# Routing of the second half of the batches through the wide transposed-logits path, with the shared-expert and expert-start schedule reordered around it

A Trainium2 kernel in raw Bass, reviewed for correctness before it was run.

## The reference

~~~python
import numpy as np
import jax
import jax.numpy as jnp
def _softmax(x, axis=-1):
    return jax.nn.softmax(x, axis=axis)
def _gelu(x):
    return jax.nn.gelu(x, approximate=True)
def _silu(x):
    return jax.nn.silu(x)
def _sigmoid(x):
    return jax.nn.sigmoid(x)
def _layernorm(x, axis=-1, eps=1e-05):
    m = jnp.mean(x, axis=axis, keepdims=True)
    v = jnp.var(x, axis=axis, keepdims=True)
    return (x - m) / jnp.sqrt(v + eps)
def _scatter_add(tgt, idx, src, axis=0):
    return tgt.at[idx].add(src)
def _segment_sum(src, seg, n):
    return jax.ops.segment_sum(src, seg, n)
kernel_name = 'mk_seq_preln_d1_jaxref_r8_56d71a'
def setup_inputs(seed: int=0):
    np.random.seed(seed)
    _w = jnp.asarray
    def _L0_attn_setup():
        import math
        import jax, jax.numpy as jnp
        import numpy as np
        B, T, H = (2, 256, 128)
        NH, WINDOW = (16, 32)
        HD = H // NH
        key = jax.random.key(seed)
        ks = jax.random.split(key, 4)
        x = jax.random.normal(ks[0], (B, T, H), dtype=jnp.float32)
        W_qkv = jax.random.normal(ks[1], (H, 3 * H), dtype=jnp.float32) * (1.0 / math.sqrt(H))
        b_qkv = jnp.zeros((3 * H,), dtype=jnp.float32)
        W_out = jax.random.normal(ks[2], (H, H), dtype=jnp.float32) * (1.0 / math.sqrt(H))
        b_out = jnp.zeros((H,), dtype=jnp.float32)
        return {'x': x, 'W_qkv': W_qkv, 'b_qkv': b_qkv, 'W_out': W_out, 'b_out': b_out}
    _L0_attn_in = _L0_attn_setup()
    def _L0_ffn_setup():
        import jax, jax.numpy as jnp
        import numpy as np
        DIM = 128
        HID = 512
        E = 8
        TOPK = 2
        ALPHA = 2.0
        B, T = (1, 256)
        DOWN_SCALE = 0.01
        key = jax.random.key(seed)
        ks = jax.random.split(key, 8)
        s = 1.0 / np.sqrt(DIM)
        sh = 1.0 / np.sqrt(HID)
        return {'x': jax.random.normal(ks[0], (B, T, DIM), jnp.float32), 'w_router': jax.random.uniform(ks[1], (DIM, E), jnp.float32, -s, s), 'w_up': jax.random.uniform(ks[2], (E - 1, DIM, HID), jnp.float32, -s, s), 'w_gate': jax.random.uniform(ks[3], (E - 1, DIM, HID), jnp.float32, -s, s), 'w_down': jax.random.normal(ks[4], (E - 1, HID, DIM), jnp.float32) * DOWN_SCALE, 'ws_up': jax.random.uniform(ks[5], (DIM, HID), jnp.float32, -s, s), 'ws_gate': jax.random.uniform(ks[6], (DIM, HID), jnp.float32, -s, s), 'ws_down': jax.random.normal(ks[7], (HID, DIM), jnp.float32) * DOWN_SCALE}
    _L0_ffn_in = _L0_ffn_setup()
    _d = {'L0_attn_x': _L0_attn_in['x'], 'L0_attn_W_qkv': _L0_attn_in['W_qkv'], 'L0_attn_b_qkv': _L0_attn_in['b_qkv'], 'L0_attn_W_out': _L0_attn_in['W_out'], 'L0_attn_b_out': _L0_attn_in['b_out'], 'L0_ffn_w_router': _L0_ffn_in['w_router'], 'L0_ffn_w_up': _L0_ffn_in['w_up'], 'L0_ffn_w_gate': _L0_ffn_in['w_gate'], 'L0_ffn_w_down': _L0_ffn_in['w_down'], 'L0_ffn_ws_up': _L0_ffn_in['ws_up'], 'L0_ffn_ws_gate': _L0_ffn_in['ws_gate'], 'L0_ffn_ws_down': _L0_ffn_in['ws_down']}
    _x0 = _d['L0_attn_x']
    _d['L0_attn_x'] = jax.random.normal(jax.random.fold_in(jax.random.key(seed), 1), (8, 512, 128), dtype=_x0.dtype)
    del _x0
    return _d
def reference(L0_attn_x, L0_attn_W_qkv, L0_attn_b_qkv, L0_attn_W_out, L0_attn_b_out, L0_ffn_w_router, L0_ffn_w_up, L0_ffn_w_gate, L0_ffn_w_down, L0_ffn_ws_up, L0_ffn_ws_gate, L0_ffn_ws_down):
    def _L0_attn_ref(x, W_qkv, b_qkv, W_out, b_out):
        import math
        import jax, jax.numpy as jnp
        import numpy as np
        B, T, H = (2, 256, 128)
        NH, WINDOW = (16, 32)
        HD = H // NH
        b, t, h = x.shape
        qkv = x @ W_qkv + b_qkv
        qkv = qkv.reshape(b, t, 3, NH, HD)
        qkv = jnp.transpose(qkv, (2, 0, 3, 1, 4))
        q, k, v = (qkv[0], qkv[1], qkv[2])
        scores = jnp.einsum('bnid,bnjd->bnij', q, k) / math.sqrt(HD)
        idx = jnp.arange(t)
        diff = idx[:, None] - idx[None, :]
        mask = (diff < 0) | (diff >= WINDOW)
        scores = jnp.where(mask[None, None], -jnp.inf, scores)
        attn = jax.nn.softmax(scores, axis=-1)
        out = jnp.einsum('bnij,bnjd->bnid', attn, v)
        out = jnp.transpose(out, (0, 2, 1, 3)).reshape(b, t, h)
        return out @ W_out + b_out
    def _L0_ffn_ref(x, w_router, w_up, w_gate, w_down, ws_up, ws_gate, ws_down):
        import jax, jax.numpy as jnp
        import numpy as np
        DIM = 128
        HID = 512
        E = 8
        TOPK = 2
        ALPHA = 2.0
        B, T = (1, 256)
        DOWN_SCALE = 0.01
        logits = x @ w_router
        probs = jax.nn.softmax(logits.astype(jnp.float32), axis=-1).astype(logits.dtype)
        topk_vals, topk_idx = jax.lax.top_k(probs, TOPK)
        up = jnp.einsum('btd,edh->ebth', x, w_up)
        gate = jax.nn.silu(jnp.einsum('btd,edh->ebth', x, w_gate))
        exp_out = jnp.einsum('ebth,ehd->ebtd', up * gate, w_down)
        out = jnp.zeros_like(x)
        eids = jnp.arange(E - 1)
        for i in range(TOPK - 1):
            idx_i = topk_idx[..., i]
            sel = (idx_i[None, :, :] == eids[:, None, None]).astype(x.dtype)
            gathered = jnp.einsum('ebt,ebtd->btd', sel, exp_out)
            out = out + ALPHA * topk_vals[..., i:i + 1] * gathered
        shared = x @ ws_up * jax.nn.silu(x @ ws_gate) @ ws_down
        return out + shared
    x = L0_attn_x
    x = x + _L0_attn_ref(_layernorm(x, axis=-1), L0_attn_W_qkv, L0_attn_b_qkv, L0_attn_W_out, L0_attn_b_out)
    x = x + _L0_ffn_ref(_layernorm(x, axis=-1), L0_ffn_w_router, L0_ffn_w_up, L0_ffn_w_gate, L0_ffn_w_down, L0_ffn_ws_up, L0_ffn_ws_gate, L0_ffn_ws_down)
    return x
_drawn_inputs = setup_inputs
def setup_inputs(seed=0):
    import zlib
    import numpy as np
    out = dict(_drawn_inputs(seed))
    spreads = {'L0_attn_b_qkv': (0.0, 0.1), 'L0_attn_b_out': (0.0, 0.1)}
    factors = {'L0_ffn_w_router': 3.015,
     'L0_ffn_w_up': 2.869,
     'L0_ffn_w_gate': 2.977,
     'L0_ffn_w_down': 2.875}
    for name, (base, spread) in spreads.items():
        noise = np.random.default_rng([zlib.crc32(name.encode()), seed]).standard_normal(out[name].shape)
        drawn = base * np.exp(spread * noise) if base else spread * noise
        out[name] = jnp.asarray(drawn.astype(out[name].dtype))
    for name, factor in factors.items():
        out[name] = (out[name] * factor).astype(out[name].dtype)
    return out
~~~

## The kernel before

This version passed the check below.

Parts that the change does not touch are left out, as marked.

~~~python
import itertools
import math
from contextlib import ExitStack
import concourse.bass as bass
from concourse import mybir
def windowed_attention_top1_moe_kernel(
    nc, x, w_qkv, b_qkv, w_out, b_out, w_router, w_up, w_gate, w_down, ws_up, ws_gate, ws_down, out
):
    f32, f32r, bf16 = mybir.dt.float32, mybir.dt.float32r, mybir.dt.bfloat16
    i32, u32 = mybir.dt.int32, mybir.dt.uint32
    ALU = mybir.AluOpType
    ACT = mybir.ActivationFunctionType
    AX = mybir.AxisListType
    B, T, D = x.shape
    P = 128
    NH, HD, WIN = 16, 8, 32
    BLK = 32
    NJ = P // BLK
    KEYS = 2 * BLK
    HPG = BLK // HD
    NG = NH // HPG
    TPB = T // P
    NT = B * TPB
    TPP = 2
    PPB = TPB // TPP
    NP = B * PPB
    HALVES = 2
    GPH = NG // HALVES
    HPB = TPP * HPG
    E = w_router.shape[1]
    NE = E - 1
    HID = w_up.shape[2]
    NC = HID // P
    SHARED = NE
    MT = (NT * P - NE) // P + NE
    TO_TILE = 1.5 * 2.0**23 * P
    GATE, TOKEN = D, D + 1
    ROW = D + 4
    LATE = 2
    WARM = 128
    FILL = 10
    PADS = 4
    RING = 4
    NOBODY = 2 * NT * P
    ALPHA, EPS = 2.0, 1e-5
    MASKED = -1e30
    SCALE = 1.0 / math.sqrt(HD)
    VW = HD + 1
    ctx = ExitStack()
    with ctx:
        place = {}
        def sb(name, shape, dt=f32):
            place[name] = nc.sbuf_base
            return ctx.enter_context(nc.sbuf_tensor(name, shape, dt))
        def sb_over(old, name, shape, dt=f32):
            return nc.alloc_sbuf_tensor_at(name, shape, dt, offset=place[old])
        def sem(name):
            return ctx.enter_context(nc.semaphore(name))
# ... lines 59 to 101 left out
        V = sb("V", [P, 2, TPB, NH, VW])
# ... lines 103 to 105 left out
        PT = sb("PT", [P, HALVES, GPH * HPB * KEYS])
        rden = sb("rden", [P, TPP, NH])
        On = sb("On", [P, TPP, D])
        OT = sb("OT", [P, TPP, D])
# ... lines 110 to 152 left out
        VD = (VD_even, VD_odd)
        K = sb_over("logit_d", "K", [P, T])
        sorted_rows = nc.dram_tensor("sorted_rows", [MT * P, 2 * ROW], f32, kind="Internal").ap()
        sorted_halves = sorted_rows.rearrange("t (a r) -> (t a) r", a=2)
        psS = ctx.enter_context(nc.psum_tensor("psS", [P, 2, 1024], f32))
        psG = psS[:, :, :].rearrange("p a (g c) -> p (a g) c", c=512)
        psO = ctx.enter_context(nc.psum_tensor("psO", [P, 2, 512], f32))
        psA = ctx.enter_context(nc.psum_tensor("psA", [P, 512], f32))
        psB = ctx.enter_context(nc.psum_tensor("psB", [P, 512], f32))
        OPC = 256
        LOGITS = 512 - NT // 2 * E
        x_in = [sem(f"x_in{b}") for b in range(B)]
        wqkv_in, bqkv_in = sem("wqkv_in"), sem("bqkv_in")
        wout_in, bout_in = sem("wout_in"), sem("bout_in")
        filled, consts_ready, bv_wide_ready = sem("filled"), sem("consts_ready"), sem("bv_wide_ready")
        bias_mm, bias_ready = sem("bias_mm"), sem("bias_ready")
        bqk_mm, bqk_ready = sem("bqk_mm"), sem("bqk_ready")
        by_dim_ready, wqk_ready = sem("by_dim_ready"), sem("wqk_ready")
        zeros_ready, head_of_ready, bk_of_ready = sem("zeros_ready"), sem("head_of_ready"), sem("bk_of_ready")
        v_ones_ready, VD_even_zero, VD_odd_zero = sem("v_ones_ready"), sem("VD_even_zero"), sem("VD_odd_zero")
# ... lines 173 to 184 left out
        exp_done, pt_done, pv_done = sem("exp_done"), sem("pt_done"), sem("pv_done")
        rden_done, on_done, ot_done = sem("rden_done"), sem("on_done"), sem("ot_done")
        op_done, proj_ready = sem("op_done"), sem("proj_ready")
        xb_done, res_done, st2_done = sem("xb_done"), sem("res_done"), sem("st2_done")
        wr_in, shared_in, experts_in = sem("wr_in"), [sem(f"shared_in{n}") for n in range(3)], [
            sem(f"experts_in{n}") for n in range(3)
        ]
        pads_written, pad_ready, rows_turned = sem("pads_written"), sem("pad_ready"), sem("rows_turned")
        xn2T_ready, logits_done = sem("xn2T_ready"), sem("logits_done")
        wide_logits_done, logitsT_ready, first_logits_done = (
            sem("wide_logits_done"), sem("logitsT_ready"), sem("first_logits_done"),
        )
        logit_d_ready, logit_e_ready = sem("logit_d_ready"), sem("logit_e_ready")
        chosen_ready, counted, gates_ready, pos_ready = (
            sem("chosen_ready"), sem("counted"), sem("gates_ready"), sem("pos_ready"),
        )
        tile_at_ready = sem("tile_at_ready")
        weights_split, rstd_ready = sem("weights_split"), sem("rstd_ready")
        rows_by_pool, rows_by_act, rows_by_dve = sem("rows_by_pool"), sem("rows_by_act"), sem("rows_by_dve")
        ln2_step, norm2_ready, first_hi_ready, first_lo_ready = (
            sem("ln2_step"), sem("norm2_ready"), sem("first_hi_ready"), sem("first_lo_ready"),
# ... lines 206 to 227 left out
        def _(sp):
            for b in range(B):
                sp.dma_start(x_all[:, b * TPB : (b + 1) * TPB, :], x_rows[:, b * TPB : (b + 1) * TPB, :]).then_inc(
                    x_in[b], 16
                )
            sp.dma_start(wr_sb[:, 0:E], w_router).then_inc(wr_in, 16)
            sp.dma_start(up_sb[:, SHARED, :], ws_up).then_inc(shared_in[0], 16)
            sp.dma_start(gate_sb[:, SHARED, :], ws_gate).then_inc(shared_in[1], 16)
# ... lines 236 to 238 left out
            def spread_values(n):
# ... lines 240 to 242 left out
                else:
                    sp.wait_ge(v_ready, n)
                if n == 1:
                    sp.wait_ge(VD_odd_zero, 1)
# ... lines 247 to 278 left out
            for e in range(NE):
                load_down(e)
            def load(i, r, wait=True):
                if wait:
                    sp.wait_ge(xT_ready, i - (RING - 1))
                for a in range(NJ):
                    w = slice(a * BLK, (a + 1) * BLK)
                    sp.dma_start(
                        xs[w, r, :, :], sorted_rows[i * P : (i + 1) * P, w].rearrange("(b p) d -> p b d", p=BLK)
                    ).then_inc(xs_in[r], 16)
            def load_base(i, r, wait=True):
                if wait:
                    sp.wait_ge(y_ready, i - (RING - 1))
                    sp.wait_ge(written[r], 16 * (i // RING))
                sp.dma_start(base[:, r, :], sorted_rows[i * P : (i + 1) * P, ROW:]).then_inc(base_in[r], 16)
            sp.wait_ge(x_scattered, 16 * NT)
            for i in range(RING):
                load(i, i, wait=False)
            sp.wait_ge(base_scattered, 16 * LATE * TPB)
            for i in range(RING):
                load_base(i, i, wait=False)
            for i in range(RING, 2 * RING - 1):
                load(i, i % RING)
            for i in range(RING, MT):
                if i + RING - 1 < MT:
                    load(i + RING - 1, (i + RING - 1) % RING)
                load_base(i, i % RING)
        @block.gpsimd
        def _(pool):
            made = [0]
            def make(ins):
                made[0] += 1
                ins.then_inc(filled, 1)
                pool.wait_ge(filled, made[0])
            make(pool.memset(wr_sb[:, E:], 0.0))
            make(pool.memset(ones_h[:, :], 1.0))
# ... lines 315 to 389 left out
            def normalise(n):
                pool.wait_ge(norm1_ready, 1 if n == 1 else 2 if n < 4 else 3)
                pool.wait_ge(xt_done, n)
                for k in range(TPB):
# ... lines 394 to 404 left out
            def residual(p):
                pool.wait_ge(proj_ready, p + 1)
                pool.wait_ge(xb_done, p // PPB + 1)
                xp = x_all[:, p * TPP : (p + 1) * TPP, :]
                pool.tensor_tensor(xp, xp, proj[:, :, :], ALU.add).then_inc(res_done, 1)
            gate_flat = gate_sb[:, :, :].rearrange("p e h -> p (e h)")
            up_flat = up_sb[:, :, :].rearrange("p e h -> p (e h)")
# ... lines 412 to 420 left out
            def split(n, low):
                e = (SHARED, *range(NE), SHARED, *range(NE))[n]
                is_gate = n < E
                if e == SHARED:
                    pool.wait_ge(shared_in[1 if is_gate else 0], 16)
                else:
                    pool.wait_ge(experts_in[1 if is_gate else 0], 16 if is_gate else 16 * NE)
                hi, whole, lo = (gate_hi, gate_flat, gate_lo) if is_gate else (up_hi, up_flat, up_lo)
                if low:
# ... lines 430 to 451 left out
            def first_parts():
                pool.wait_ge(xn2T_ready, 1)
                pool.wait_ge(pv_done, (B - 1) * TPB + 1)
                pool.tensor_copy(xn2T_hi[:, 0:T], xn2T[:, 0:T]).then_inc(first_hi_ready, 1)
# ... lines 456 to 466 left out
            EARLY, SPLITS = 5 * PPB, PPB
# ... lines 468 to 532 left out
            def scatter_half(g, half, done):
# ... lines 534 to 537 left out
                ).then_inc(done, 16)
            pool.wait_ge(pads_written, 16 * -(-MT // PADS))
            pool.wait_ge(gates_ready, 1)
            pool.wait_ge(pos_ready, 1)
# ... lines 542 to 562 left out
            for r in range(RING):
                pool.wait_ge(written[r], 16 * ((MT - 1 - r) // RING + 1))
        @block.scalar
        def _(act):
# ... lines 567 to 569 left out
            act.dma_start(bout_sb[:, :], b_out.rearrange("(a n) -> a n", a=1)).then_inc(bout_in, 16)
            act.wait_ge(filled, after["ones"])
            nc.scalar.activation(first_exp[:, :], ones[:, 0:1], ACT.Exp)
            act.wait_ge(filled, after["ident"])
            in_dims = "p (t g h d) -> p t g d h"
            nc.scalar.copy(
# ... lines 576 to 579 left out
            for t in range(2):
# ... lines 581 to 583 left out
                ).then_inc(wqk_ready, 1)
            act.dma_start(gate_sb[:, 0:NE, :], w_gate.rearrange("e p h -> p e h")).then_inc(experts_in[1], 16)
            def normalise_first():
                act.wait_ge(shift_ready, 1)
# ... lines 588 to 592 left out
            def evict_xnT(n, first=False):
                act.wait_ge(xt_done, n + 1)
                if not first:
                    act.wait_ge(v_done, n)
                    act.wait_ge(k_done, n)
                nc.scalar.copy(xnT[:, :], psA[:, :]).then_inc(xnT_ready, 1)
            def evict_q(n, odd, first=False):
                act.wait_ge(q_done, n + 1)
# ... lines 601 to 619 left out
            def evict_v(n, odd):
                act.wait_ge(v_done, n + 1)
                if n >= 2:
                    act.wait_ge(v_in[odd], 16 * 2 * NJ * (n // 2))
                nc.scalar.copy(
                    V[:, odd, :, :, 0:HD], psB[:, :].rearrange("k (t h d) -> k t h d", t=TPB, d=HD)
                ).then_inc(v_ready, 1)
            def exponentials(p, half):
                act.wait_ge(shifted, p * HALVES + half + 1)
                if p > 0:
                    act.wait_ge(pt_done, (p - 1) * HALVES + half + 1)
                nc.scalar.activation(Pr[:, half, :], psS[:, half, :], ACT.Exp, scale=SCALE).then_inc(exp_done, 1)
            def evict_proj(p):
                act.wait_ge(op_done, p + 1)
                if p > 0:
                    act.wait_ge(res_done, p)
                nc.scalar.copy(proj[:, :, :], psO[:, :, OPC : OPC + D]).then_inc(proj_ready, 1)
            act.wait_ge(bqk_mm, 1)
            nc.scalar.copy(bqk_sb[:, :], psB[:, 0:2]).then_inc(bqk_ready, 1)
            normalise_first()
            evict_xnT(0, first=True)
# ... lines 641 to 651 left out
            def turned_batch(b):
                act.wait_ge(rows_turned, b + 1)
                act.wait_ge(s_done, HALVES * ((B - 1) * PPB if b < 4 else NP))
                bank = psO[:, 1, :] if b == B - 1 else psA[:, :]
                nc.scalar.copy(xn2T[:, b * T : (b + 1) * T], bank).then_inc(xn2T_ready, 1)
            def high_part(b):
                act.wait_ge(xn2T_ready, b + 1)
                act.wait_ge(pv_done, NT)
                nc.scalar.copy(xn2T_hi[:, b * T : (b + 1) * T], xn2T[:, b * T : (b + 1) * T]).then_inc(xn2T_hi_ready, 1)
            def pair(p):
                b, h = divmod(p, PPB)
# ... lines 663 to 682 left out
            pair(NP - 3)
            normalise_rows(4, 1)
            turned_batch(0)
            turned_batch(1)
            pair(NP - 2)
            turned_batch(2)
            turned_batch(3)
            pair(NP - 1)
            turned_batch(4)
            act.wait_ge(wide_logits_done, 1)
            nc.scalar.copy(logitsT[:, :], psB[:, :]).then_inc(logitsT_ready, 1)
            def shared_silu(b, c, first=False):
                act.wait_ge(g_done, b * NC + (c + 1))
                if c >= 2 or not first:
                    act.wait_ge(h_done, b * NC + (c - 1))
                else:
                    act.wait_ge(pv_done, NT)
                nc.scalar.activation(sg[:, c % 2, :], psS[:, c % 2, 512:], ACT.Silu).then_inc(silu_done, 1)
            shared_silu(0, 0, first=True)
            normalise_rows(6, 2)
            shared_silu(0, 1, first=True)
            turned_batch(5)
            high_part(1)
            shared_silu(0, 2)
            turned_batch(6)
            turned_batch(7)
            shared_silu(0, 3)
            high_part(2)
            shared_silu(1, 0)
            act.wait_ge(logit_d_ready, 2)
            nc.scalar.activation(logit_e[:, :, :], logit_d[:, :, :], ACT.Exp).then_inc(logit_e_ready, 1)
            shared_silu(1, 1)
            high_part(3)
            shared_silu(1, 2)
            shared_silu(1, 3)
            for c in range(NC):
                shared_silu(2, c)
                high_part(4 + c)
            for b in range(3, B - 1):
                for c in range(NC):
                    shared_silu(b, c)
            def turned_rows(i, r):
                act.wait_ge(xT_ready, i + 1)
                if r >= 2:
                    act.wait_ge(eu_done, i - 1)
                nc.scalar.copy(xsT[:, r % 2, 0, :], xT[:, r % 2, :]).then_inc(xsT_ready, 1)
            def expert_step(s, r, ug=True, ht=True, xt=True):
                if xt:
                    turned_rows(s + 1, r + 1)
# ... lines 732 to 738 left out
                if ht:
                    act.wait_ge(ehT_done, s)
                    nc.scalar.copy(hsT[:, (r + 1) % 2, :], psO[:, (r + 1) % 2, :]).then_inc(ehT_ready, 1)
            for c in range(NC - 1):
                shared_silu(B - 1, c)
# ... lines 744 to 751 left out
        def _(dve):
# ... lines 753 to 769 left out
            nc.vector.memset(VD_even[:, 0 : TPB // 2, :, :, :, :], 0.0).then_inc(VD_even_zero, 1)
            dve.wait_ge(filled, after["ident"])
            nc.vector.tensor_reduce(
                head_of[:, :], ident[:, :].rearrange("p (g d h) -> p h g d", g=NG, d=HD), AX.XY, ALU.add
# ... lines 774 to 792 left out
            nc.vector.tensor_scalar(bk_of[:, :], head_of[:, :], bqk_sb[:, 1:2], None, ALU.mult).then_inc(bk_of_ready, 1)
            dve.wait_ge(filled, after["ones"])
            nc.vector.tensor_scalar(bv_wide[:, :], ones[:, 0:P], bqkv_sb[:, 2:3], None, ALU.mult).then_inc(
                bv_wide_ready, 1
            )
            input_stats(1, stats1_done)
            dve.wait_ge(bias_mm, 1)
            nc.vector.tensor_copy(attn_bias[:, 0, :], psO[:, 1, 0:D]).then_inc(bias_ready, 1)
            dve.wait_ge(k_done, 1)
            dve.wait_ge(bk_of_ready, 1)
# ... lines 803 to 823 left out
            def divide_heads(p):
                dve.wait_ge(rden_done, p + 1)
                for t in range(TPP):
# ... lines 827 to 831 left out
                    )
                last.then_inc(on_done, 1)
            def turn_heads(p):
                dve.wait_ge(on_done, p + 1)
                if p > 0:
                    dve.wait_ge(op_done, p)
# ... lines 838 to 846 left out
            def moments_after(p):
                dve.wait_ge(res_done, p + 1)
                for g in range(p * TPP, (p + 1) * TPP):
                    moments(g)
# ... lines 851 to 869 left out
            def last_residual():
                dve.wait_ge(op_done, NP)
                dve.wait_ge(xb_done, B)
                x_last = x_all[:, NT - TPP :, :]
                nc.vector.tensor_tensor(x_last, x_last, psO[:, :, OPC : OPC + D], ALU.add).then_inc(res_done, 1)
                dve.wait_ge(res_done, NP)
                for g in range(NT - TPP, NT):
                    moments(g)
# ... lines 878 to 881 left out
                    g = (B - 1) * TPB + k
                    last = nc.vector.tensor_scalar(
                        rows[:, g, 0, 0:D], x_all[:, g, :], last_mv[:, k, 0:1], rstd[:, g : g + 1],
                        ALU.subtract, ALU.mult,
                    )
                if hi == TPB:
                    last.then_inc(rows_by_dve, 1)
            def low_parts(b):
                dve.wait_ge(xn2T_hi_ready, b)
                if b < 4:
                    dve.wait_ge(wide_logits_done, 1)
                else:
                    dve.wait_ge(logits_done, (b - 3) * TPB)
                t = slice(b * T, (b + 1) * T)
                nc.vector.tensor_tensor(xn2T_lo[:, t], xn2T[:, t], xn2T_hi[:, t].bitcast(f32), ALU.subtract).then_inc(
                    xn2T_lo_ready, 1
                )
            def shared_hidden(b, c, first=False):
                dve.wait_ge(u_done, b * NC + (c + 1))
                dve.wait_ge(silu_done, b * NC + (c + 1))
                if not first:
                    dve.wait_ge(down_done, b)
                nc.vector.tensor_tensor(hT[:, c, :], psS[:, c % 2, 0:512], sg[:, c % 2, :], ALU.mult).then_inc(h_done, 1)
            def shared_residual(b):
                dve.wait_ge(down_done, b + 1)
                xb = x_all[:, bass.ds(b * TPB, TPB), :]
                nc.vector.tensor_tensor(
                    xb, xb, psO[:, 1, :].rearrange("p (k d) -> p k d", d=D), ALU.add
                ).then_inc(base_done, 1)
            def wide(a):
                return a.unsqueeze(2).to_broadcast([P, NT, E])
            def find_largest(first):
                if first:
                    t = slice(0, NT // 2)
                    dve.wait_ge(first_logits_done, 1)
                    logits = psB[:, :].rearrange("p (k b e) -> p b k e", b=NJ, e=BLK)[:, :, :, 0:E]
                else:
                    t = slice(NT // 2, NT)
                    dve.wait_ge(logits_done, NT // 2)
                    logits = psO[:, 0, LOGITS:].rearrange("p (b k e) -> p b k e", k=TPB, e=E)
                best_of = top[:, t].rearrange("p (b k) -> p b k", k=TPB)
                then(nc.vector.tensor_reduce(best_of, logits, AX.X, ALU.max))
                nc.vector.tensor_tensor(
                    logit_d[:, t, :].rearrange("p (b k) e -> p b k e", k=TPB), logits,
                    best_of.unsqueeze(3).to_broadcast([P, NT // 2 // TPB, TPB, E]), ALU.subtract,
                ).then_inc(logit_d_ready, 1)
            def choose_first():
                then(nc.vector.scalar_tensor_tensor(
                    out=chosen[:, :, :], in0=logit_d[:, :, :], scalar=0.0,
# ... lines 931 to 933 left out
            def mark_choices():
# ... lines 935 to 939 left out
                    chosen_h[:, :, :].rearrange("p e g -> p g e"), chosen[:, :, 0:NE]
                ).then_inc(chosen_ready, 1)
                then(nc.vector.tensor_scalar(has_expert[:, :], chosen[:, :, NE], -ALPHA, ALPHA, ALU.mult, ALU.add))
            def gates():
                dve.wait_ge(logit_e_ready, 1)
                then(nc.vector.tensor_reduce(esum[:, :], logit_e[:, :, :], AX.X, ALU.add))
                then(nc.vector.reciprocal(esum[:, :], esum[:, :]))
                nc.vector.tensor_tensor(rows[:, :, 1, GATE], esum[:, :], has_expert[:, :], ALU.mult).then_inc(gates_ready, 1)
            flat = "p e g -> p (e g)"
            def count_choices():
                in_tile = psB[:, 0 : NE * NT]
                dve.wait_ge(counted, 1)
                then(nc.vector.tensor_tensor_scan(
                    seen[:, :, :].rearrange(flat), ones[:, 0 : NE * NT], in_tile, 0.0, ALU.mult, ALU.add
                ))
                then(nc.vector.tensor_tensor(
                    pos3[:, :, :].rearrange(flat), seen[:, :, :].rearrange(flat), in_tile, ALU.subtract
                ))
            def round_counts():
                then(nc.vector.tensor_tensor(count[:, :], seen[:, :, NT - 1], pos3[:, :, 0], ALU.subtract))
                then(nc.vector.tensor_scalar(rows_of[:, :], count[:, :], 0.5 * P - 0.5, TO_TILE, ALU.add, ALU.add))
                then(nc.vector.tensor_scalar(rows_of[:, :], rows_of[:, :], -TO_TILE, None, ALU.add))
            def place_choices():
                then(nc.vector.tensor_tensor_scan(rows_end[:, :], ones[:, 0:NE], rows_of[:, :], 0.0, ALU.mult, ALU.add))
                then(nc.vector.tensor_tensor(shift[:, :], rows_end[:, :], rows_of[:, :], ALU.subtract))
# ... lines 965 to 989 left out
            def expert_x(i, r):
                dve.wait_ge(xs_in[r % RING], NJ * loads(i, r))
                nc.vector.transpose(
                    xT[:, r % 2, :], xs[:, r % RING, :, :].rearrange("p b d -> p (b d)")
                ).then_inc(xT_ready, 1)
            def expert_low_parts(i, r):
                dve.wait_ge(xsT_ready, i + 1)
                hi = xsT[:, r % 2, 0, :].bitcast(f32)
# ... lines 998 to 1000 left out
            shared_hidden(0, 0, first=True)
            last_residual()
            aggregate(2)
            aggregate(3)
            dve.wait_ge(consts_ready, 1)
            shared_hidden(0, 1, first=True)
            normalise_last(0, TPP, 1)
            normalise_last(TPP, TPB, 2)
            shared_hidden(0, 2, first=True)
            find_largest(first=True)
            low_parts(1)
            shared_hidden(0, 3, first=True)
            find_largest(first=False)
            dve.wait_ge(logit_d_ready, 2)
            choose_first()
            mark_choices()
            low_parts(2)
            shared_hidden(1, 0)
            shared_residual(0)
            count_choices()
            shared_hidden(1, 1)
            round_counts()
            place_choices()
            place_in_choices()
            shared_hidden(1, 2)
            gates()
            place_tokens()
            shared_hidden(1, 3)
            low_parts(3)
            shared_hidden(2, 0)
            shared_residual(1)
            experts_of_tiles()
            for c in range(1, NC):
                shared_hidden(2, c)
                low_parts(3 + c)
            low_parts(B - 1)
            for b in range(3, B - 1):
                shared_hidden(b, 0)
                shared_residual(b - 1)
                for c in range(1, NC):
                    shared_hidden(b, c)
            shared_hidden(B - 1, 0)
            shared_residual(B - 2)
            for c in range(1, NC - 1):
                shared_hidden(B - 1, c)
            expert_x(0, 0)
            expert_low_parts(0, 0)
            expert_x(1, 1)
            shared_hidden(B - 1, NC - 1)
            for k in range(TPB):
                xk = x_all[:, (B - 1) * TPB + k, :]
                dve.wait_ge(down_done, B - 1 + (k + 1))
                nc.vector.tensor_tensor(xk, xk, psO[:, k % 2, 0:D], ALU.add).then_inc(base_done, 1)
            def expert_step(s, r, ug=True, down=True, xt=True):
                if xt:
                    expert_low_parts(s + 1, r + 1)
                if ug:
                    dve.wait_ge(eu_done, s + 1)
                    dve.wait_ge(esilu_done, s + 1)
# ... lines 1060 to 1067 left out
                    q = (r - 2) % RING
                    dve.wait_ge(ey_done, s - 1)
                    dve.wait_ge(base_in[q], loads(s - 2, r - 2))
                    if r - 2 >= RING:
                        dve.wait_ge(written[q], loads(s - 2, r - 2) - 16)
                    nc.vector.scalar_tensor_tensor(
                        out=y[:, q, :], in0=psB[:, 0:D], scalar=base[:, q, GATE : GATE + 1], in1=base[:, q, 0:D],
                        op0=ALU.mult, op1=ALU.add,
                    ).then_inc(y_ready, 1)
            for s in range(MT - 1):
                expert_step(s, s, down=s >= 2)
            expert_step(MT - 1, MT - 1, xt=False)
            expert_step(MT, MT, ug=False, xt=False)
            expert_step(MT + 1, MT + 1, ug=False, xt=False)
        @block.tensor
        def _(pe):
            mm = nc.tensor.matmul
            def turn_x(n, first=False):
                if first:
# ... lines 1087 to 1096 left out
            def keys(n):
                pe.wait_ge(xnT_ready, n + 1)
                if n == 0:
                    mm(psB[:, 0 : T // 2], wqk_sb[:, 1, :], xnT[:, 0 : T // 2], start=True, stop=True)
                    mm(psO[:, 0, 0 : T // 2], wqk_sb[:, 1, :], xnT[:, T // 2 :], start=True, stop=True).then_inc(k_done, 1)
                    return
                if n >= 2:
                    pe.wait_ge(v_ready, n - 1)
                mm(psB[:, :], wqk_sb[:, 1, :], xnT[:, :], start=True, stop=True).then_inc(k_done, 1)
            def values(n):
                if n > 0:
# ... lines 1108 to 1153 left out
            def weigh_values(p, t):
                b, half = divmod(p, PPB)
                if t == 0:
                    pe.wait_ge(pt_done, (p + 1) * HALVES)
                    if p > 0:
                        pe.wait_ge(on_done, p)
                        pe.wait_ge(proj_ready, p)
                    pe.wait_ge(v_in[b % 2], 16 * 2 * NJ * (b // 2 + 1))
                for hh in range(HPG):
                    for c in range(2):
# ... lines 1164 to 1176 left out
            def keep_warm(bank, n):
                for _ in range(n):
                    mm(bank, ones_h[:, :], ones_h[:, :], start=True, stop=True)
            pe.wait_ge(filled, after["ones_h"])
            keep_warm(psS[:, 0, 0:P], WARM // 2)
            pe.wait_ge(filled, after["ident"])
            pe.wait_ge(bqkv_in, 16)
            pe.wait_ge(by_dim_ready, 1)
            mm(psB[:, 0:2], by_dim[:, :], bqkv_sb[:, 0:2], start=True, stop=True).then_inc(bqk_mm, 1)
            keep_warm(psS[:, 0, 0:P], 3 * WARM // 8)
            turn_x(0, first=True)
# ... lines 1188 to 1192 left out
            mm(psO[:, 1, 0:D], bv_wide[:, :], wout_sb[:, :], start=True, stop=False)
            mm(psO[:, 1, 0:D], ones[0:1, 0:P], bout_sb[0:1, :], start=False, stop=True).then_inc(bias_mm, 1)
            pe.wait_ge(bqk_ready, 1)
            keys(0)
            queries(0)
            pe.wait_ge(bias_ready, 1)
            values(0)
            pe.wait_ge(filled, after["masks"])
            pe.wait_ge(zeros_ready, 1)
            scores(0, 0)
            scores(0, 1)
            def turn_rows(b):
                if b == 0:
                    pe.wait_ge(q_ready, B)
                elif b < B - 1:
                    pe.wait_ge(xn2T_ready, b)
                else:
                    pe.wait_ge(res_done, NP)
                if b in (0, 1, 2, 5):
                    pe.wait_ge(rows_by_pool, (0, 1, 2, 5).index(b) + 1)
                elif b < B - 1:
                    pe.wait_ge(rows_by_act, (3, 4, 6).index(b) + 1)
                else:
                    pe.wait_ge(rows_by_dve, 1)
                for k in range(TPB):
                    w = slice(k * P, (k + 1) * P)
                    bank = psO[:, 1, w] if b == B - 1 else psA[:, w]
                    last = nc.tensor.transpose(bank, rows[:, b * TPB + k, 0, 0:D], ident[:, :])
                last.then_inc(rows_turned, 1)
            def route_wide():
                pe.wait_ge(wr_in, 16)
                pe.wait_ge(filled, after["ones_h"])
                pe.wait_ge(v_ready, B - 1)
                pe.wait_ge(xn2T_ready, NJ)
                for j in range(NJ):
                    last = mm(
                        psB[j * BLK : (j + 1) * BLK, :], wr_sb[:, :], xn2T[:, j * T : (j + 1) * T], start=True, stop=True
                    )
                last.then_inc(wide_logits_done, 1)
            def turn_logits():
                pe.wait_ge(logitsT_ready, 1)
                for k in range(TPB):
                    w = slice(k * P, (k + 1) * P)
                    last = nc.tensor.transpose(psB[:, w], logitsT[:, w], ident[:, :])
                last.then_inc(first_logits_done, 1)
            def route(b):
                pe.wait_ge(xn2T_ready, b + 1)
                if b == 4:
                    pe.wait_ge(on_done, NP)
                    pe.wait_ge(res_done, NP)
                for g in range(b * TPB, (b + 1) * TPB):
                    at = LOGITS + (g - NT // 2) * E
                    mm(
                        psO[:, 0, at : at + E], xn2T[:, g * P : (g + 1) * P], wr_sb[:, 0:E], start=True, stop=True
                    ).then_inc(logits_done, 1)
            def rank_tokens():
                pe.wait_ge(consts_ready, 1)
                pe.wait_ge(xn2T_ready, B - 1)
                pe.wait_ge(chosen_ready, 1)
                ch = chosen_h[:, :, :].rearrange("p e g -> p (e g)")
                mm(psA[:, 0 : NE * NT], before_h[:, :], ch, start=True, stop=True)
                mm(psB[:, 0 : NE * NT], ones_h[:, :], ch, start=True, stop=True).then_inc(counted, 1)
            def shared_up(b, c, first=False, lower=False):
                if c >= 2 or not first:
                    pe.wait_ge(h_done, b * NC + (c - 1))
# ... lines 1258 to 1269 left out
                    mm(bank, hi, first_lo[:, :] if first or lower else xn2T_lo[:, t], start=False, stop=False)
                    mm(bank, hi, xn2T_hi[:, t], start=False, stop=True).then_inc(done, 1)
            def shared_down(b, first=False):
                pe.wait_ge(h_done, b * NC + NC)
                if first:
                    pe.wait_ge(xn2T_ready, B)
                else:
                    pe.wait_ge(base_done, b)
                for k in range(TPB):
                    if k == TPB - 1 and first:
                        rank_tokens()
                    for c in range(NC):
                        last = mm(
                            psO[:, 1, k * D : (k + 1) * D], hT[:, c, k * P : (k + 1) * P],
                            down_sb[:, SHARED, c * D : (c + 1) * D], start=(c == 0), stop=(c == NC - 1),
                        )
                last.then_inc(down_done, 1)
            for p in range(NP):
                b, h = divmod(p, PPB)
                n = b + 1
# ... lines 1290 to 1307 left out
                    scores(p + 1, 1)
                if p >= NP - 3:
                    turn_rows(2 * (p - NP + 3))
                elif h == 0:
                    if p == 0:
                        keys(n)
                    queries(n)
                else:
                    turn_x(n + 1)
            route_wide()
            pe.wait_ge(weights_split, 2 * E + 2)
            pe.wait_ge(shared_in[2], 16)
            shared_up(0, 0, first=True)
            for t in range(TPP):
                weigh_values(NP - 1, t)
            shared_up(0, 1, first=True)
            project(NP - 1)
            turn_rows(5)
            turn_logits()
            shared_up(0, 2, lower=True)
            route(4)
            route(5)
            turn_rows(6)
            turn_rows(7)
            shared_up(0, 3, lower=True)
            route(6)
            route(7)
            shared_up(1, 0)
            shared_down(0, first=True)
            shared_up(1, 1)
            for c in range(2, NC):
                shared_up(1, c)
            for b in range(2, B - 1):
                shared_up(b, 0)
                shared_down(b - 1)
                for c in range(1, NC):
                    shared_up(b, c)
            shared_up(B - 1, 0)
            shared_down(B - 2)
            for c in range(1, NC - 1):
                shared_up(B - 1, c)
# ... lines 1349 to 1385 left out
            pe.wait_ge(weights_split, 4 * E)
            pe.wait_ge(experts_in[2], 16 * NE)
            pe.wait_ge(tile_at_ready, 1)
            shared_up(B - 1, NC - 1)
# ... lines 1390 to 1413 left out
_INS = [
# ... lines 1415 to 1417 left out
def kernel(**inputs):
# ... lines 1419 to 1423 left out
    for name in _INS:
        a = np.ascontiguousarray(inputs[name])
        arrays[f"in_{name}"] = a
        args.append(nc.dram_tensor(f"in_{name}", a.shape, mybir.dt.from_np(a.dtype), kind="ExternalInput").ap())
    x = arrays["in_L0_attn_x"]
    args.append(nc.dram_tensor("out", x.shape, mybir.dt.from_np(x.dtype), kind="ExternalOutput").ap())
# ... lines 1430 to 1432 left out
~~~

## The change

The logits of batches 4 to 7 are computed the way those of batches 0 to 3 already are: four 32-row matmuls fill psB, ScalarE evicts it to `logitsT`, and PE transposes it back. This replaces sixteen small matmuls into psO. The ranking, gating and placement steps are then spread between the shared expert's hidden steps so that no engine waits long. At the start of the expert phase, three row loads go ahead of the base loads, and the low part of tile 1 is made before the last shared residual.

~~~diff
--- before.py
+++ after.py
@@ -159,9 +159,8 @@
         psO = ctx.enter_context(nc.psum_tensor("psO", [P, 2, 512], f32))
         psA = ctx.enter_context(nc.psum_tensor("psA", [P, 512], f32))
         psB = ctx.enter_context(nc.psum_tensor("psB", [P, 512], f32))
         OPC = 256
-        LOGITS = 512 - NT // 2 * E
         x_in = [sem(f"x_in{b}") for b in range(B)]
         wqkv_in, bqkv_in = sem("wqkv_in"), sem("bqkv_in")
         wout_in, bout_in = sem("wout_in"), sem("bout_in")
         filled, consts_ready, bv_wide_ready = sem("filled"), sem("consts_ready"), sem("bv_wide_ready")
@@ -190,11 +189,9 @@
             sem(f"experts_in{n}") for n in range(3)
         ]
         pads_written, pad_ready, rows_turned = sem("pads_written"), sem("pad_ready"), sem("rows_turned")
         xn2T_ready, logits_done = sem("xn2T_ready"), sem("logits_done")
-        wide_logits_done, logitsT_ready, first_logits_done = (
-            sem("wide_logits_done"), sem("logitsT_ready"), sem("first_logits_done"),
-        )
+        wide_logits_done, logitsT_ready = sem("wide_logits_done"), sem("logitsT_ready")
         logit_d_ready, logit_e_ready = sem("logit_d_ready"), sem("logit_e_ready")
         chosen_ready, counted, gates_ready, pos_ready = (
             sem("chosen_ready"), sem("counted"), sem("gates_ready"), sem("pos_ready"),
         )
@@ -293,13 +290,13 @@
                 sp.dma_start(base[:, r, :], sorted_rows[i * P : (i + 1) * P, ROW:]).then_inc(base_in[r], 16)
             sp.wait_ge(x_scattered, 16 * NT)
             for i in range(RING):
                 load(i, i, wait=False)
+            for i in range(RING, 2 * RING - 1):
+                load(i, i % RING)
             sp.wait_ge(base_scattered, 16 * LATE * TPB)
             for i in range(RING):
                 load_base(i, i, wait=False)
-            for i in range(RING, 2 * RING - 1):
-                load(i, i % RING)
             for i in range(RING, MT):
                 if i + RING - 1 < MT:
                     load(i + RING - 1, (i + RING - 1) % RING)
                 load_base(i, i % RING)
@@ -688,10 +685,14 @@
             turned_batch(2)
             turned_batch(3)
             pair(NP - 1)
             turned_batch(4)
-            act.wait_ge(wide_logits_done, 1)
-            nc.scalar.copy(logitsT[:, :], psB[:, :]).then_inc(logitsT_ready, 1)
+            def evict_logits(part):
+                act.wait_ge(wide_logits_done, part + 1)
+                if part > 0:
+                    act.wait_ge(logits_done, part)
+                nc.scalar.copy(logitsT[:, :], psB[:, :]).then_inc(logitsT_ready, 1)
+            evict_logits(0)
             def shared_silu(b, c, first=False):
                 act.wait_ge(g_done, b * NC + (c + 1))
                 if c >= 2 or not first:
                     act.wait_ge(h_done, b * NC + (c - 1))
@@ -704,20 +705,21 @@
             turned_batch(5)
             high_part(1)
             shared_silu(0, 2)
             turned_batch(6)
+            shared_silu(0, 3)
             turned_batch(7)
-            shared_silu(0, 3)
             high_part(2)
             shared_silu(1, 0)
-            act.wait_ge(logit_d_ready, 2)
-            nc.scalar.activation(logit_e[:, :, :], logit_d[:, :, :], ACT.Exp).then_inc(logit_e_ready, 1)
-            shared_silu(1, 1)
+            evict_logits(1)
             high_part(3)
-            shared_silu(1, 2)
-            shared_silu(1, 3)
+            for c in range(1, NC):
+                shared_silu(1, c)
             for c in range(NC):
                 shared_silu(2, c)
+                if c == 0:
+                    act.wait_ge(logit_d_ready, 2)
+                    nc.scalar.activation(logit_e[:, :, :], logit_d[:, :, :], ACT.Exp).then_inc(logit_e_ready, 1)
                 high_part(4 + c)
             for b in range(3, B - 1):
                 for c in range(NC):
                     shared_silu(b, c)
@@ -887,12 +889,9 @@
                 if hi == TPB:
                     last.then_inc(rows_by_dve, 1)
             def low_parts(b):
                 dve.wait_ge(xn2T_hi_ready, b)
-                if b < 4:
-                    dve.wait_ge(wide_logits_done, 1)
-                else:
-                    dve.wait_ge(logits_done, (b - 3) * TPB)
+                dve.wait_ge(wide_logits_done, 1 if b < 4 else 2)
                 t = slice(b * T, (b + 1) * T)
                 nc.vector.tensor_tensor(xn2T_lo[:, t], xn2T[:, t], xn2T_hi[:, t].bitcast(f32), ALU.subtract).then_inc(
                     xn2T_lo_ready, 1
                 )
@@ -909,17 +908,12 @@
                     xb, xb, psO[:, 1, :].rearrange("p (k d) -> p k d", d=D), ALU.add
                 ).then_inc(base_done, 1)
             def wide(a):
                 return a.unsqueeze(2).to_broadcast([P, NT, E])
-            def find_largest(first):
-                if first:
-                    t = slice(0, NT // 2)
-                    dve.wait_ge(first_logits_done, 1)
-                    logits = psB[:, :].rearrange("p (k b e) -> p b k e", b=NJ, e=BLK)[:, :, :, 0:E]
-                else:
-                    t = slice(NT // 2, NT)
-                    dve.wait_ge(logits_done, NT // 2)
-                    logits = psO[:, 0, LOGITS:].rearrange("p (b k e) -> p b k e", k=TPB, e=E)
+            def find_largest(part):
+                t = slice(part * NT // 2, (part + 1) * NT // 2)
+                dve.wait_ge(logits_done, part + 1)
+                logits = psB[:, :].rearrange("p (k b e) -> p b k e", b=NJ, e=BLK)[:, :, :, 0:E]
                 best_of = top[:, t].rearrange("p (b k) -> p b k", k=TPB)
                 then(nc.vector.tensor_reduce(best_of, logits, AX.X, ALU.max))
                 nc.vector.tensor_tensor(
                     logit_d[:, t, :].rearrange("p (b k) e -> p b k e", k=TPB), logits,
@@ -945,14 +939,15 @@
                 then(nc.vector.tensor_reduce(esum[:, :], logit_e[:, :, :], AX.X, ALU.add))
                 then(nc.vector.reciprocal(esum[:, :], esum[:, :]))
                 nc.vector.tensor_tensor(rows[:, :, 1, GATE], esum[:, :], has_expert[:, :], ALU.mult).then_inc(gates_ready, 1)
             flat = "p e g -> p (e g)"
+            in_tile = psB[:, 0 : NE * NT]
             def count_choices():
-                in_tile = psB[:, 0 : NE * NT]
                 dve.wait_ge(counted, 1)
                 then(nc.vector.tensor_tensor_scan(
                     seen[:, :, :].rearrange(flat), ones[:, 0 : NE * NT], in_tile, 0.0, ALU.mult, ALU.add
                 ))
+            def count_before():
                 then(nc.vector.tensor_tensor(
                     pos3[:, :, :].rearrange(flat), seen[:, :, :].rearrange(flat), in_tile, ALU.subtract
                 ))
             def round_counts():
@@ -1006,30 +1001,31 @@
             shared_hidden(0, 1, first=True)
             normalise_last(0, TPP, 1)
             normalise_last(TPP, TPB, 2)
             shared_hidden(0, 2, first=True)
-            find_largest(first=True)
+            find_largest(0)
             low_parts(1)
             shared_hidden(0, 3, first=True)
-            find_largest(first=False)
+            low_parts(2)
+            find_largest(1)
             dve.wait_ge(logit_d_ready, 2)
             choose_first()
+            shared_hidden(1, 0)
             mark_choices()
-            low_parts(2)
-            shared_hidden(1, 0)
             shared_residual(0)
+            shared_hidden(1, 1)
+            low_parts(3)
             count_choices()
-            shared_hidden(1, 1)
+            shared_hidden(1, 2)
+            count_before()
             round_counts()
+            shared_hidden(1, 3)
             place_choices()
             place_in_choices()
-            shared_hidden(1, 2)
-            gates()
             place_tokens()
-            shared_hidden(1, 3)
-            low_parts(3)
             shared_hidden(2, 0)
             shared_residual(1)
+            gates()
             experts_of_tiles()
             for c in range(1, NC):
                 shared_hidden(2, c)
                 low_parts(3 + c)
@@ -1046,8 +1042,9 @@
             expert_x(0, 0)
             expert_low_parts(0, 0)
             expert_x(1, 1)
             shared_hidden(B - 1, NC - 1)
+            expert_low_parts(1, 1)
             for k in range(TPB):
                 xk = x_all[:, (B - 1) * TPB + k, :]
                 dve.wait_ge(down_done, B - 1 + (k + 1))
                 nc.vector.tensor_tensor(xk, xk, psO[:, k % 2, 0:D], ALU.add).then_inc(base_done, 1)
@@ -1073,9 +1070,10 @@
                     nc.vector.scalar_tensor_tensor(
                         out=y[:, q, :], in0=psB[:, 0:D], scalar=base[:, q, GATE : GATE + 1], in1=base[:, q, 0:D],
                         op0=ALU.mult, op1=ALU.add,
                     ).then_inc(y_ready, 1)
-            for s in range(MT - 1):
+            expert_step(0, 0, down=False, xt=False)
+            for s in range(1, MT - 1):
                 expert_step(s, s, down=s >= 2)
             expert_step(MT - 1, MT - 1, xt=False)
             expert_step(MT, MT, ug=False, xt=False)
             expert_step(MT + 1, MT + 1, ug=False, xt=False)
@@ -1218,34 +1216,28 @@
                     w = slice(k * P, (k + 1) * P)
                     bank = psO[:, 1, w] if b == B - 1 else psA[:, w]
                     last = nc.tensor.transpose(bank, rows[:, b * TPB + k, 0, 0:D], ident[:, :])
                 last.then_inc(rows_turned, 1)
-            def route_wide():
-                pe.wait_ge(wr_in, 16)
-                pe.wait_ge(filled, after["ones_h"])
-                pe.wait_ge(v_ready, B - 1)
-                pe.wait_ge(xn2T_ready, NJ)
+            def route(part):
+                if part == 0:
+                    pe.wait_ge(wr_in, 16)
+                    pe.wait_ge(filled, after["ones_h"])
+                    pe.wait_ge(v_ready, B - 1)
+                else:
+                    pe.wait_ge(logit_d_ready, 1)
+                pe.wait_ge(xn2T_ready, (part + 1) * NJ)
                 for j in range(NJ):
+                    b = part * NJ + j
                     last = mm(
-                        psB[j * BLK : (j + 1) * BLK, :], wr_sb[:, :], xn2T[:, j * T : (j + 1) * T], start=True, stop=True
+                        psB[j * BLK : (j + 1) * BLK, :], wr_sb[:, :], xn2T[:, b * T : (b + 1) * T], start=True, stop=True
                     )
                 last.then_inc(wide_logits_done, 1)
-            def turn_logits():
-                pe.wait_ge(logitsT_ready, 1)
+            def turn_logits(part):
+                pe.wait_ge(logitsT_ready, part + 1)
                 for k in range(TPB):
                     w = slice(k * P, (k + 1) * P)
                     last = nc.tensor.transpose(psB[:, w], logitsT[:, w], ident[:, :])
-                last.then_inc(first_logits_done, 1)
-            def route(b):
-                pe.wait_ge(xn2T_ready, b + 1)
-                if b == 4:
-                    pe.wait_ge(on_done, NP)
-                    pe.wait_ge(res_done, NP)
-                for g in range(b * TPB, (b + 1) * TPB):
-                    at = LOGITS + (g - NT // 2) * E
-                    mm(
-                        psO[:, 0, at : at + E], xn2T[:, g * P : (g + 1) * P], wr_sb[:, 0:E], start=True, stop=True
-                    ).then_inc(logits_done, 1)
+                last.then_inc(logits_done, 1)
             def rank_tokens():
                 pe.wait_ge(consts_ready, 1)
                 pe.wait_ge(xn2T_ready, B - 1)
                 pe.wait_ge(chosen_ready, 1)
@@ -1275,10 +1267,10 @@
                     pe.wait_ge(xn2T_ready, B)
                 else:
                     pe.wait_ge(base_done, b)
                 for k in range(TPB):
-                    if k == TPB - 1 and first:
-                        rank_tokens()
+                    if k == TPB // 2 and first:
+                        turn_logits(1)
                     for c in range(NC):
                         last = mm(
                             psO[:, 1, k * D : (k + 1) * D], hT[:, c, k * P : (k + 1) * P],
                             down_sb[:, SHARED, c * D : (c + 1) * D], start=(c == 0), stop=(c == NC - 1),
@@ -1313,31 +1305,29 @@
                         keys(n)
                     queries(n)
                 else:
                     turn_x(n + 1)
-            route_wide()
+            route(0)
             pe.wait_ge(weights_split, 2 * E + 2)
             pe.wait_ge(shared_in[2], 16)
             shared_up(0, 0, first=True)
             for t in range(TPP):
                 weigh_values(NP - 1, t)
             shared_up(0, 1, first=True)
             project(NP - 1)
             turn_rows(5)
-            turn_logits()
+            turn_logits(0)
             shared_up(0, 2, lower=True)
-            route(4)
-            route(5)
             turn_rows(6)
+            shared_up(0, 3, lower=True)
             turn_rows(7)
-            shared_up(0, 3, lower=True)
-            route(6)
-            route(7)
             shared_up(1, 0)
+            route(1)
             shared_down(0, first=True)
             shared_up(1, 1)
-            for c in range(2, NC):
-                shared_up(1, c)
+            shared_up(1, 2)
+            rank_tokens()
+            shared_up(1, 3)
             for b in range(2, B - 1):
                 shared_up(b, 0)
                 shared_down(b - 1)
                 for c in range(1, NC):
~~~

## The check

The check is the build for the chip, then a run in the instruction-level simulator with its race detector on. The run must end, and the outputs must be finite and agree with the reference within bounds. The ways it can end:

A. it passes
B. a data race: two accesses to the same memory (SBUF, PSUM or DRAM) that nothing orders, a PSUM bank conflict among them
C. a semaphore race: a wait that different increments can meet, or an increment or clear that is not ordered with a wait and can change what the wait sees
D. deadlock or hang: instructions wait on each other for ever, whether the build finds the cycle, the simulator stops, or the run times out
E. NaN or inf turns up in an output or on the way
F. wrong values: finite, but they differ from the reference by more than the check allows
G. a read of memory that was never written or still holds another tile's data, or an access out of bounds
H. the build refuses the kernel: no space, an operand or instruction that the hardware rules do not allow, or a check of the builder such as low-precision accumulation
I. the chip stops the program with an error

## The review, before the run

Sizes: B=8, TPB=4, NT=32, NC=4, NP=16, NJ=4, MT=38, RING=4.

**psB, the bank that is now used twice.** Its accesses form one chain:
- `route(0)` raises `wide_logits_done` to 1, and `evict_logits(0)` raises `logitsT_ready` to 1.
- `turn_logits(0)` raises `logits_done` to 1, and `find_largest(0)` raises `logit_d_ready` to 1.
- `route(1)` waits `pe.wait_ge(logit_d_ready, 1)`. The reduce inside `find_largest` is closed by `then`, so both DVE reads have ended.
- `evict_logits(1)` waits for `wide_logits_done` 2, `turn_logits(1)` for `logitsT_ready` 2, and `find_largest(1)` for `logits_done` 2.
- `rank_tokens` overwrites psB only after `chosen_ready`, which DVE raises after `find_largest(1)`.
- `count_before` now reads psB later, but PE passes `tile_at_ready` before the expert phase, and DVE reaches that increment after it.

**logitsT.** The second write waits `act.wait_ge(logits_done, part)` with part 1, so the first transposes have read it. Its lifetime is longer than before. Its allocation is not shown, so an overlay by another router buffer cannot be excluded outright.

**xn2T.** The wait on logits before `low_parts` indicates that the low part replaces data the router reads. Batches 1–3 wait for count 1 and batches 4–7 for count 2, which matches what the two `route` calls read.

**psO.** The removed `route(4)` waits (`on_done`, `res_done` at NP) guarded bank 0, which the router no longer touches. `turn_rows(7)` still waits `res_done` 16 before bank 1. That also covers bank 0 for the later shared down projection of batch B-1, a loop of its own outside `shared_down`. `shared_down(0)` waits `xn2T_ready` 8, after the eviction of bank 1.

**psA.** `rank_tokens` still waits `xn2T_ready` 7, so the rows of batch 6 have left the bank.

**Deadlock trace.**
- PE `shared_up(1,0)` needs `h_done` 3. `route(1)` needs `turned_batch(7)`, which ACT runs after `shared_silu(0,3)`; PE likewise runs `turn_rows(7)` after `shared_up(0,3)`.
- DVE blocks in `find_largest(1)` before `shared_hidden(1,0)`. PE reaches `turn_logits(1)` with `h_done` 4, already given by `shared_hidden(0,3)`. ACT reaches `evict_logits(1)` after `shared_silu(1,0)`, which needs `h_done` 3 and `g_done` 5 from `shared_up(1,0)`.
- `low_parts(2)` needs `high_part(2)`, which is ahead of all that on ACT.
- `shared_up(1,2)` needs `h_done` 5. `rank_tokens` needs `mark_choices`, which follows `shared_hidden(1,0)`. `count_choices` follows `shared_hidden(1,1)`, which needs nothing from `rank_tokens`.
- `gates` waits for `logit_e`, now after `shared_silu(2,0)`. That needs `h_done` 7, met by `shared_hidden(1,2)`.

**SP order.** Loads 4, 5 and 6 wait for `xT_ready` 1, 2 and 3. The third comes from `expert_x(2)`, which must run in expert step 0, since step 1 begins with the low part of tile 2. Base data is first used in step 2, so the later base loads close no cycle. Ring reuse is safe: load(4) starts after `expert_x(0)`, so `xs_in[0]` has one load's increments in flight. These loads read columns 0–127, while late base scatters write the other half-row. Loads 0–3 already ran without the base wait.

**Early `expert_low_parts(1, 1)`.** It waits `xsT_ready` 2 from `turned_rows(1,1)`. That needs `xT_ready` 2 and, with r=1, no `eu_done`. Step 0 passes `xt=False`, so the low part is not made twice. `expert_x` must have its own range guard, because step MT-2 has `xt=True` with no tile MT.

**Layout and numerics.** After the transpose, column k·128 + j·32 + e holds tile 4·(4·part + j) + k, which `find_largest` reads into `top` and `logit_d` for that half. The router still uses fp32 operands, and `wr_sb[:, E:]` is zeroed. Every partition and column of psB is written before eviction.

**Least trust.** Two hidden places deserve it: the buffers `place_tokens` touches now that it precedes `gates`, and the guard around `expert_x`. Nothing visible makes either fail.

Chances: A 0.83, B 0.05, C 0.01, D 0.05, E 0.01, F 0.02, G 0.01, H 0.01, I 0.01.

Forecast: A.

## The result

The version passed the check. It also gave the right result on a Trainium2 chip.

## Which parts matter

Each of these was run through the same check:

- the change without its part at lines 300 to 720 (from `for i in range(RING, 2 * RING - 1):`) of the kernel before: deadlocked ("DeadlockException: Deadlock detected! / simulate(): machine quiescent with 45 timeline(s) still parked — deadlock: /   core 0 I-1466: parked on SemWait { wait: SyncWait { sync_type: semaphore, id: 177, ant_name: Some("logit_d_ready"), wait_mode: sem_ge_imm, wait_value: Some(2), wait_reg: None }, receive_overhead_ns: 8 }")

## Why

The check ran to the end, and the outputs were finite and within bounds. One run with a part left out shows that the change cannot do without that part.

**psB in two rounds.** PE, ACT and DVE use the bank in turn. `route(0)` raises `wide_logits_done` to 1, and `evict_logits(0)` raises `logitsT_ready` to 1. `turn_logits(0)` then raises `logits_done` to 1, and `find_largest(0)` raises `logit_d_ready` to 1. The second round starts only at `pe.wait_ge(logit_d_ready, 1)`, after DVE has finished reading the first. That line is the explicit guard. Whether another wait also holds `route(1)` back is not settled by the code shown: `shared_up(1, 0)`, ahead of it on PE, reads the low part of batch 1, which DVE makes after `find_largest(0)`, and the waits for that read lie in lines left out.

**The second eviction.** In ACT's code order, `evict_logits(1)` follows `shared_silu(1, 0)`, and the Exp with its `act.wait_ge(logit_d_ready, 2)` follows `shared_silu(2, 0)`. The second count of `logit_d_ready` needs `logits_done` 2, which needs `logitsT_ready` 2, which only the second eviction gives.

In the run without the part at lines 300 to 720, ACT keeps its old code. It copies `logitsT` once, and after `shared_silu(1, 0)` it waits for `logit_d_ready` 2.
- On PE, the second `turn_logits` stands in `shared_down(0)` and waits for a second `logitsT_ready` that no instruction raises.
- On DVE, `find_largest(1)` waits for `logits_done` 2, ahead of its own increment of `logit_d_ready`.
- ACT waits for that increment.

The tool's "parked on SemWait" line names `logit_d_ready` with wait value 2, which fits ACT. The new code with the Exp moved ahead of `evict_logits(1)` would close a true cycle over the same engines (not run).

**rank_tokens.** On DVE, `mark_choices` now follows `shared_hidden(1, 0)`, which executes `dve.wait_ge(down_done, b)` with b=1. `down_done` rises at the end of `shared_down(0)`. The old `rank_tokens` stood inside `shared_down(0)` and waited for `chosen_ready`, which `mark_choices` gives. Left there, PE and DVE would wait for each other (not run). In its new place it follows `shared_up(1, 2)`, whose visible wait is `h_done` 5, which `shared_hidden(1, 0)` supplies. Its own wait for `chosen_ready` is met by `mark_choices`, which comes next on DVE.

**Counts.** `logits_done` now ends at 2 instead of 16. `low_parts` therefore waits for `wide_logits_done`, 1 or 2. Its old wait of `(b - 3) * TPB`, 4 for batch 4, would never have been met (not run).

**Values.** After the transposes, column k·128 + j·32 + e belongs to tile 4·(4·part + j) + k. `find_largest` uses that layout and offsets `t` by `part * NT // 2`, that is by 16.

**Start of the experts.** `expert_low_parts(1, 1)` moved ahead of the last residual, and step 0 is called with `xt=False`. Had step 0 kept `xt`, the low part of tile 1 would have been made twice and any counter raised in its left-out lines would have run one ahead (not run). Loads 4 to 6 wait for `xT_ready` 1 to 3. Base rows are first consumed in DVE step 2, so delaying the base loads closes no cycle in the code shown.

**Not settled.** The omitted part joins an SP edit to the ACT edits, so that run says nothing separate about the SP order. Line 300 is the old load loop; whether the loop inserted above it was also left out is not shown. The ACT half is enough to explain its deadlock from the code. The guard around `expert_x`, the body of `place_tokens` and any overlay on `logitsT` lie in lines left out. Only the pass and the chip run vouch for them.

## On a chip

A simulator pass alone is no proof for the chip. Here a Trainium2 run also gave the right result; how many runs or input sets that covers is not shown.

## The review in hindsight

The forecast was right. The deciding step was the psB chain, followed semaphore by semaphore through both rounds, together with placing `evict_logits(1)` after `shared_silu(1,0)` and the Exp after `shared_silu(2,0)`. The run with that part left out, which has no second eviction, deadlocked.

There is one real gap. The deadlock trace says "`rank_tokens` needs `mark_choices`, which follows `shared_hidden(1,0)`" but omits that `shared_hidden(1,0)` also waits for `down_done` 1. That wait is why `rank_tokens` had to leave `shared_down(0)`. The conclusion stands, because PE now finishes `shared_down(0)` before it reaches `rank_tokens`, but the trace did not close this edge. The line `dve.wait_ge(down_done, b)` in `shared_hidden` shows it.

The two places it trusted least lay in lines left out, and the pass bore them out.

## What to carry to other kernels

When a buffer's single produce, evict and consume round becomes two, list every engine's second increment and check that it stands, in that engine's code, before any wait that depends on it. The run with the second eviction left out parked on `logit_d_ready`, two semaphores downstream of the missing increment of `logitsT_ready`, so follow a parked wait back to the increment that is missing. When a semaphore's increments become coarser, check every wait on it against the new final count.
